# A change to a kernel

A Trainium2 kernel in Tile. Each change is traced through the code before it is run; then its result is given, and at the end why.

## The inputs

From the reference program:

~~~python
kernel_name = 'mk_adj_resnorm_d1_adj_64_67bb22'
def setup_inputs(seed: int = 0):
    np.random.seed(seed)
    _w = jnp.asarray
    def _rec_inputs():
        import jax
        import jax.numpy as jnp
        _gk = jax.random.key(seed)
        x = -0.000929 + 1 * jax.random.normal(jax.random.fold_in(_gk, 1), (8, 2048, 64), jnp.float32)
        _w = (1.0 + jnp.arange(2048, dtype=jnp.float32)) ** -0.5
        _w = _w / _w.mean()
        _pij = jnp.clip(0.00390625 * _w[:, None] * _w[None, :], 0.0, 1.0)
        _a = jax.random.uniform(jax.random.fold_in(_gk, 2), (2048, 2048)) < _pij
        adj = _a.astype(jnp.int32)
        return x, adj
    x, adj = _rec_inputs()
    def _L0_gnn_setup():
        import jax, jax.numpy as jnp
        import numpy as np
        NEG = -1e+16
        LN_EPS = 1e-05
        def _gat_layer(h, mask, b):
            scores = jnp.einsum('...nd,...md->...nm', h, h)
            scores = jnp.where(mask, scores, NEG)
            attn = jax.nn.softmax(scores, axis=-1)
            return jnp.einsum('...nm,...md->...nd', attn, h) + b
        key = jax.random.key(seed)
        ks = jax.random.split(key, 6)
        B, N, C, H, D = (8, 2048, 64, 4, 64)
        x = jax.random.normal(ks[0], (B, N, C), dtype=jnp.float32)
        graph = jax.random.randint(ks[1], (N, N), 0, 2, dtype=jnp.int32)
        bnd_h = float(np.sqrt(6.0 / (C + D)))
        Wh = jax.random.uniform(ks[2], (H, D, C), jnp.float32, -bnd_h, bnd_h)
        bh = jnp.zeros((H, D), jnp.float32)
        bnd_o = float(np.sqrt(6.0 / (H * D + D)))
        Wo = jax.random.uniform(ks[3], (D, H * D), jnp.float32, -bnd_o, bnd_o)
        bo = jnp.zeros((D,), jnp.float32)
        gamma = jnp.ones((D,), jnp.float32)
        beta = jnp.zeros((D,), jnp.float32)
        return {'x': x, 'graph': graph, 'Wh': Wh, 'bh': bh, 'Wo': Wo, 'bo': bo, 'gamma': gamma, 'beta': beta}
    _L0_gnn_all = _L0_gnn_setup()
    _L0_gnn_in = {k: v for k, v in _L0_gnn_all.items() if k in ('Wh', 'bh', 'Wo', 'bo', 'gamma', 'beta', )}
    del _L0_gnn_all
    return {
        "x": x,
        "adj": adj,
        "L0_gnn_Wh": _L0_gnn_in["Wh"],
        "L0_gnn_bh": _L0_gnn_in["bh"],
        "L0_gnn_Wo": _L0_gnn_in["Wo"],
        "L0_gnn_bo": _L0_gnn_in["bo"],
        "L0_gnn_gamma": _L0_gnn_in["gamma"],
        "L0_gnn_beta": _L0_gnn_in["beta"],
    }
~~~

## The kernel

This version passes the check below. Parts that the changes do not touch are left out, as marked.

~~~python
from contextlib import ExitStack
import math
import concourse.bass as bass
import concourse.tile as tile
from concourse import mybir
from concourse.masks import make_identity
from concourse._compat import with_exitstack
F32 = mybir.dt.float32
I32 = mybir.dt.int32
BF16 = mybir.dt.bfloat16
U8 = mybir.dt.uint8
U16 = mybir.dt.uint16
AF = mybir.ActivationFunctionType
OP = mybir.AluOpType
# ... lines 15 to 20 left out
BASE = 59
SET = 13
# ... lines 23 to 28 left out
def general_kernel(ctx: ExitStack, tc: tile.TileContext, x, adj, Wh, bh, Wo, bo, gamma, beta, out):
    nc = tc.nc
    B, N, C = x.shape
    H, D, _ = Wh.shape
    P = 128
    NB = N // P
    GI = 2
    GR = GI * P
    NG = NB // GI
    HP = H // 2
    HALF = N // 2
    const = ctx.enter_context(tc.tile_pool(name="const", bufs=1))
# ... lines 41 to 45 left out
    def slot(dtype, name):
        return epool.tile([P, N], dtype, tag="e", name=name)
# ... lines 48 to 50 left out
    def evacuate(dst, src):
        turn[0] += 1
        if turn[0] % 2:
            nc.scalar.copy(dst, src)
        else:
            nc.vector.tensor_copy(dst, src)
    ident = const.tile([P, P], F32, name="ident")
    make_identity(nc, ident)
# ... lines 59 to 72 left out
    def transpose_x(bp, st):
        xT[bp] = big.tile([P, N], F32, tag="xT", name=f"xT{bp}", bufs=2)
        for c in range(N // 512):
            p = bank(f"px{bp}_{c}")
            for k in range(4):
                nc.tensor.transpose(p[:, k * P:(k + 1) * P],
                                    st[:, 4 * c + k].rearrange("p b d -> p (b d)"), ident)
# ... lines 80 to 94 left out
    for q in range(HP):
        nc.tensor.transpose(pw[:, q * P:(q + 1) * P], wst[:, q].rearrange("p r c -> p (r c)"), ident)
        nc.tensor.transpose(pw[:, 256 + q * D:256 + (q + 1) * D], wos[:, q * P:(q + 1) * P], ident[:D, :D])
# ... lines 98 to 101 left out
    h2T = big.tile([P, N], F32, name="h2T")
# ... lines 103 to 105 left out
    def load_mask(r):
# ... lines 107 to 109 left out
        nc.vector.tensor_tensor(diag, diag, ident, OP.add)
        bias[r] = const.tile([P, N], BF16, name=f"bias{r}")
        nc.gpsimd.tensor_scalar(bias[r], st, 0.0, NEG, OP.is_le, OP.mult)
    class Unit:
# ... lines 114 to 117 left out
        def prepare(self):
# ... lines 119 to 123 left out
            n, rows = self.n, slice(self.b2 * C, (self.b2 + 1) * C)
            w = whT[rows, self.hp * P:(self.hp + 1) * P]
            xt = xT[self.bp]
            self.hT = big.tile([P, N], F32, tag="hT", name=f"hT{n}")
            for c in range(N // 512):
                p = bank(f"ph{n}_{c}")
                nc.tensor.matmul(p, w, xt[rows, c * 512:(c + 1) * 512], start=True, stop=True)
                evacuate(self.hT[:, c * 512:(c + 1) * 512], p)
            self.hN = hNs[n % 2]
            for c in range(NB // 4):
                p = bank(f"pn{n}_{c}")
                for k in range(4):
                    m = 4 * c + k
                    nc.tensor.matmul(p[:, k * P:(k + 1) * P], xt[rows, m * P:(m + 1) * P], w,
# ... lines 138 to 141 left out
        def scores(self, g, step):
            n = self.n
            i, half = divmod(step, 2)
            r = g * GI + i
            if half == 0:
# ... lines 147 to 152 left out
            for c in range(HALF // 512):
                for j in range(2):
                    rows = slice(j * D, (j + 1) * D)
                    c0 = half * HALF + c * 512
                    nc.tensor.matmul(ps[j][:, c * 512:(c + 1) * 512], self.hT[rows, r * P:(r + 1) * P],
                                     self.hT[rows, c0:c0 + 512], start=True, stop=True)
            cols = slice(half * HALF, (half + 1) * HALF)
            for j in range(2):
                e, mx = self.E[g, i, j]
                nc.vector.tensor_tensor_reduce(
                    out=e[:, cols], in0=ps[j], in1=bias[r][:, cols], scale=-1.0,
                    scalar=mx[:, 0:1] if half else FMAX, op0=OP.add, op1=OP.min,
                    accum_out=mx[:, half:half + 1])
                if half:
                    nc.scalar.activation(e, e, AF.Exp, bias=mx[:, 1:2], scale=-1.0)
        def values(self, g, between):
            n = self.n
            O = [psum.tile([P, GR], F32, tag=f"o{j}", name=f"o{n}_{g}_{j}", bufs=1) for j in range(2)]
            def turned(m):
                p = bank(f"pt{n}_{g}_{m}")
                for j in range(2):
                    for i in range(GI):
                        k = (j * GI + i) * P
                        nc.tensor.transpose(p[:, k:k + P], self.E[g, i, j][0][:, m * P:(m + 1) * P], ident)
# ... lines 177 to 179 left out
                else:
                    nc.scalar.copy(t, p)
# ... lines 182 to 196 left out
            lo, hi = slice(0, D), slice(D, 2 * D)
# ... lines 198 to 204 left out
            nc.vector.tensor_scalar(z, z, b, None, OP.add)
            nc.vector.scalar_tensor_tensor(z, z, SLOPE, z, OP.mult, OP.max)
            return lambda: self.finish(g, z) if self.second else self.project(g, z)
        def project(self, g, z):
            p = bank(f"pp{self.n}_{g}")
            w = woT[:, self.hp, :]
            rows = slice(self.b2 * D, (self.b2 + 1) * D)
# ... lines 212 to 224 left out
        def finish(self, g, z):
            n, K = self.n, 2 * GI
            p = bank(f"pf{n}_{g}")
            for i in range(GI):
                nc.tensor.transpose(p[:, i * P:(i + 1) * P], z[:, i * P:(i + 1) * P], ident)
                r = (g * GI + i) * P
                nc.tensor.transpose(p[:, GR + i * P:GR + (i + 1) * P], xT[self.bp][:, r:r + P], ident)
            rows = p.rearrange("p (s k d) -> p s k d", s=2, d=D)
            y = work.tile([P, K, D], F32, tag="y", name=f"y{n}_{g}", bufs=2)
            def norm(src, tag):
                st = small.tile([P, 4, K], F32, tag="st", name=f"st{n}_{g}_{tag}", bufs=2)
                sq = work.tile([P, K, D], F32, tag="rz", name=f"sq{n}_{g}_{tag}")
                nc.vector.tensor_reduce(st[:, 0, :], src, AX.X, OP.add)
# ... lines 238 to 240 left out
                nc.vector.tensor_reduce(st[:, 1, :], sq, AX.X, OP.add)
                nc.vector.tensor_scalar(st[:, 2, :], st[:, 1, :], 1.0 / D, EPS, OP.mult, OP.add)
# ... lines 243 to 260 left out
    todo = [(u, g) for u in units for g in range(NG)]
# ... lines 262 to 264 left out
    for k, (u, g) in enumerate(todo):
# ... lines 266 to 277 left out
        if u.second and u.bp + 1 < B // 2:
            if g == NG - 5:
                xst = load_x(u.bp + 1)
            if g == NG - 3:
# ... lines 282 to 292 left out
def fast_kernel(ctx: ExitStack, tc: tile.TileContext, x, adj, Wh, bh, Wo, bo, gamma, beta, out, flag):
    nc = tc.nc
    B, N, C = x.shape
    H, D, _ = Wh.shape
    P = 128
    NB = N // P
    Q = B // 2
    HP = H // 2
    K1 = D + 1
    PW = 2 * K1
    ROW = Q * PW
    PO = 2 * (D + 1)
    NS = (N - BASE) // SET
    NG = (NS + 1) // 2
    M = SET * H
    GM = 2 * Q * SET
# ... lines 309 to 311 left out
    NR = (NS + FIRST - 1) // FIRST
    HALFN = N // 2
    NHB = (NS + S10 - 1) // S10
    assert NS * SET == N - BASE and HUB % 4 == 0 and BASE <= HUB <= 64 and NS % S10 == 0 and (NS - ROT) % S10 == 0
    def firsts(s0, n):
        while n > 0:
            a = (s0 + ROT) % NS
            w = min(n, NS - a)
            yield s0, BASE + a, w
            s0, n = s0 + w, n - w
    def spans(p0, n):
        for a, b, shift in ((0, BASE, 0), (BASE, BASE + NS - ROT, ROT), (BASE + NS - ROT, BASE + NS, ROT - NS), (BASE + NS, N, 0)):
# ... lines 324 to 326 left out
    def set0(g):
        return min(2 * g, NS - 2)
    def quad(m):
        s0 = min(4 * m, NS - 2)
        return s0, min(4, NS - s0)
    const = ctx.enter_context(tc.tile_pool(name="const", bufs=1))
    dram = ctx.enter_context(tc.tile_pool(name="scratch", bufs=1, space=bass.MemoryType.DRAM))
    stage = ExitStack()
    early = stage.enter_context(tc.tile_pool(name="early", bufs=1))
# ... lines 336 to 342 left out
    def half(k):
        return slice(k * 64, (k + 1) * 64)
    def rows_tile(name):
        return rowp.tile([P, Q, PW], F32, tag="rows", name=name)
    def sums(p):
        return slice(p * K1, (p + 1) * K1)
    nc.scalar.preload_act_table_set("natural_log_exp_and_others")
    ident = const.tile([P, P], F32, name="ident")
    make_identity(nc, ident)
    identb = const.tile([P, P], BF16, name="identb")
    nc.vector.tensor_copy(identb, ident)
# ... lines 354 to 356 left out
    gram = early.tile([P, H, P], F32, name="gram")
# ... lines 358 to 360 left out
    bob = early.tile([P, 2, D], F32, name="bob")
    gam = const.tile([P, D], F32, name="gam")
    bet = const.tile([P, D], F32, name="bet")
    table1 = dram.tile([N, ROW], F32, name="table1")
    table2 = dram.tile([N, ROW], F32, name="table2")
    NV = (NS + 7) // 8
    rall = const.tile([P, NG + 2, 8], F32, name="rall")
    rall2 = const.tile([P, NV + 1, 8], F32, name="rall2")
    xT = early.tile([P, Q, N], F32, name="xT")
    own = const.tile([P, Q, NS * SET], F32, name="own")
    ownh = const.tile([P, 2, 2 * HUB], F32, name="ownh")
    keysi = const.tile([P, NS], I32, name="keysi")
    index = const.tile([P, NS], I32, name="index")
    mask = const.tile([P, NS, M], U8, name="mask")
# ... lines 375 to 395 left out
    in_round = [min(FIRST, NS - FIRST * r) for r in range(NR)]
# ... lines 397 to 401 left out
    for r in range(2):
        nc.sync.dma_start(out=wnat[half(r)], in_=Wh.rearrange("h d c -> d h c"))
# ... lines 404 to 410 left out
    for k in range(2):
        nc.gpsimd.dma_start(out=bob[:, k, :], in_=bo.partition_broadcast(P))
# ... lines 413 to 417 left out
    nc.gpsimd.memset(gram, 0.0)
# ... lines 419 to 421 left out
    def make_powers():
        nc.gpsimd.memset(powers, 0.0)
        d = powers[:, :3 * (32 + S10)].rearrange("p (g c) -> p g c", g=3)[:, :, :S10]
        for k in range(SET):
            nc.gpsimd.affine_select(out=d, in_=d, pattern=[[0, 3], [-1, S10]], base=-S10 * k, channel_multiplier=1,
                                    compare_op=OP.not_equal, fill=float(N << k))
# ... lines 428 to 435 left out
        for h in range(2):
# ... lines 437 to 439 left out
            for at, node, n_ in spans(BASE, NS):
                nc.vector.memset(number[64:65, h, (node - h + 1) // 2:(node + n_ - h + 1) // 2], float(at - node))
    def weights():
        pw = two("pw")
        for h in range(H):
            for r in range(2):
                w = wnat[half(r), h, :]
                nc.tensor.matmul(pw[half(r), r, h * D:(h + 1) * D], w, w, start=True, stop=True)
                nc.tensor.matmul(pw[half(r), r, (H + h) * D:(H + h + 1) * D], w, ident[half(r), half(r)],
                                 start=True, stop=True)
        for r in range(2):
            nc.vector.tensor_copy(gram[half(r), :, half(r)], pw[half(r), r, :H * D].rearrange("c (h e) -> c h e", h=H))
            nc.scalar.copy(whT[half(r), :], pw[half(r), r, H * D:])
        po = two("po")
        for hp in range(HP):
            nc.tensor.matmul(po[:, 0, hp * D:(hp + 1) * D], wos[:, hp * P:(hp + 1) * P], ident[:D, :D], start=True, stop=True)
        nc.vector.tensor_copy(woT.rearrange("p q d -> p (q d)"), po[:, 0, :HP * D])
    def turn(tp, rows):
        for q in range(Q):
            nc.tensor.transpose(tp[:, q * P:(q + 1) * P], rows[:, q, 1:1 + P], ident)
    def leaky(cat, n, name):
        z = work.tile([P, HP, 2, n], F32, tag="z", name=name, bufs=3)
        for hp in range(HP):
            nc.scalar.activation(z[:, hp], cat[:, :, hp * n:(hp + 1) * n], AF.Identity, bias=bhp[:, hp:hp + 1], scale=1.0)
# ... lines 464 to 467 left out
    def project(ot, cat, n):
        for hp in range(HP):
            for s in range(2):
                for j in range(2):
                    h = 2 * hp + j
                    nc.tensor.matmul(cat[half(j), s, hp * n:(hp + 1) * n], whT[half(s), h * D:(h + 1) * D],
                                     ot[half(s), h, :], start=True, stop=True)
    spare = own.bitcast(BF16).rearrange("p q n -> p (q n)")
    hubm = spare[:HUB, :N]
    hubs = spare[:HUB, N:N + NS * SET]
# ... lines 478 to 495 left out
    def hub_sets(b):
        return b * S10, min(S10, NS - b * S10)
    def hub_by_sets(c):
        k = slice(c * SET // 4, (c + 1) * SET // 4)
        nc.scalar.copy(hubs.rearrange("n (s k) -> n s k", k=SET)[:, :, k],
                       hubm[:, BASE:].rearrange("n (k s) -> n s k", s=NS)[:, :, k])
# ... lines 502 to 514 left out
    def hub_columns():
        py = two("pyh")
        for t in range(2):
            for h in range(H):
                nc.tensor.matmul(py[:, t, h * 2 * HUB:(h + 1) * 2 * HUB], gram[:, h, :],
# ... lines 520 to 522 left out
    def turn_x(i):
        tp = two(f"px{i}")
        turn(tp[:, 0, :], xrow[i])
        nc.scalar.copy(xT[:, :, i * P:(i + 1) * P], tp[:, 0, :].rearrange("c (q n) -> c q n", q=Q))
    def hub_scores(i, t):
        sp = two(f"sh{i}_{t}")
        for k in range(2):
            for p in range(2):
                for r in range(2):
                    nc.tensor.matmul(sp[half(r), p, k * HW:(k + 1) * HW],
                                     xT[half(p), 2 * t + k, i * P + r * 64:i * P + (r + 1) * 64],
                                     yh[half(p), t, k * HW:(k + 1) * HW], start=True, stop=True)
# ... lines 535 to 540 left out
    def hub_values(i, t):
        for v in range(2):
            for k in range(2):
                for p in range(2):
                    for u in range(2):
                        c0 = (2 * p + k) * HW + (2 * v + u) * HV
                        nc.tensor.matmul(hubo[t][half(u), v, k * PO + p * K1:k * PO + (p + 1) * K1], es[t][:, c0:c0 + 64],
                                         xrow[i][:, 2 * t + k, sums(p)], start=(i == 0 and k == 0 and p == 0),
                                         stop=(i == NB - 1), skip_group_check=True)
    def hub_end(t):
        op = hubo[t][:, :, :2 * PO].rearrange("a v (k c) -> a v k c", k=2)
        r = rall[:, NG + t, :].rearrange("a (v k p) -> a v k p", v=2, k=2)
# ... lines 553 to 558 left out
    def hub_later(t, new):
        n = 2 * HUB
        osb = hub_osb[t]
        def turn_back():
            pt = bank[0]
            for v in range(2):
                for k in range(2):
                    nc.tensor.transpose(pt[:, (2 * v + k) * P:(2 * v + k + 1) * P], osb[:, v, k, :], ident)
            ot = held["oth", t] = work.tile([P, H, n], F32, tag="ot", name=f"otbh{t}")
            nc.scalar.copy(ot.rearrange("c h (w n) -> c h w n", w=8),
                           pt.rearrange("c (w n) -> c w n", w=8)[:, :, :HV].rearrange("c w (n h) -> c h w n", h=H))
        def through_heads():
            cat = new(f"cath{t}", "C")
            project(held.pop(("oth", t)), cat, n)
            z = held["zh", t] = leaky(cat, n, f"zh{t}")
            leak(z)
        def to_table():
            z = held.pop(("zh", t))
            ph = new(f"hh{t}", "S")
            for p in range(2):
                for hp in range(HP):
                    v = z[:, hp, p, :].rearrange("d (v k m) -> d k v m", v=2, k=2)
                    nc.tensor.matmul(ph[half(p), 0, :n], woT[:, hp, :], v, start=(hp == 0), stop=(hp == HP - 1))
            nc.vector.tensor_copy(ownh[:, t, :], ph[:, 0, :n])
            nc.tensor.transpose(ph[:n, 1, :P], ownh[:, t, :], ident)
            r = rowts[t]
            nc.vector.tensor_tensor(r[:n, 1:1 + P], ph[:n, 1, :P], bob[:n].rearrange("n p d -> n (p d)"), OP.add)
            dst = table2[:BASE, :].rearrange("n (q c) -> q n c", q=Q)
# ... lines 587 to 594 left out
    byset = adj[BASE:, :].rearrange("(k s) m -> k s m", s=NS)
    def load_adj(r, t, m):
        s0 = FIRST * r + S10 * t
        ns = min(S10, NS - s0)
# ... lines 599 to 609 left out
        if m == 1:
# ... lines 611 to 613 left out
            for h in range(2):
# ... lines 615 to 622 left out
                assert c + w <= NS
                ones_at(a[:np_, h, :7 * NS].rearrange("p (k c) -> p k c", c=NS)[:, 1:, c:c + w], [[-2 * ns, 6], [-2, w]], -2 * ns - f)
                n0 = BASE + NS + s0
# ... lines 626 to 628 left out
                ones_at(a[:np_, h, c:c + 6 * NS].rearrange("p (k c) -> p k c", c=NS)[:, :, :w], [[-2 * ns, 6], [-2, w]], -ns - f)
    def powers_of(ns, g):
        return powers[:ns * SET, g * 32:(g + 1) * 32]
    def keep_keys(dst, pk):
        w = HALFN // (SEG // 2)
        nc.scalar.copy(dst.rearrange("p (j q) -> p j q", q=w), pk.rearrange("p b c -> p (b c)").rearrange("p (q j) -> p j q", q=w))
    def make_keys(r, t3, new):
# ... lines 636 to 648 left out
        part = slice(2 * t3 * 32, (2 * t3 + 2) * 32)
        keep_keys(keys[r % 2][part, :], pk[part])
    def pick(r):
# ... lines 652 to 675 left out
        def slots():
            nc.vector.tensor_copy(over[:, 2 * r + 1:2 * r + 2], best[:, P - 1:P])
            pb = two(f"pb{r}")[:, 0, :] if r == 0 else bank[0]
            nc.tensor.transpose(pb[:, :P], best, ident)
            for c, a, n in runs:
                nc.vector.tensor_copy(keysi[:, a:a + n], pb[:, c:c + n])
            t = work.tile([P, 14, SET], I32, tag="member", name=f"spare{r}").rearrange("p s k -> p (s k)")
            nc.vector.tensor_scalar(index[:, s0:s0 + n_r], keysi[:, s0:s0 + n_r], N - 1, None, OP.bitwise_and)
            nc.vector.tensor_scalar(t[:, :n_r], keysi[:, s0:s0 + n_r], float(N), float(N), OP.is_lt, OP.mult)
            nc.vector.tensor_tensor(index[:, s0:s0 + n_r], index[:, s0:s0 + n_r], t[:, :n_r], OP.add)
        slots.turns = True
        todo.append(slots)
        def members(a, b):
            def job():
                w = b - a
                t = work.tile([P, 14, SET], I32, tag="member", name=f"member{a}")
                nc.vector.tensor_tensor(t[:, :w], keysi[:, a:b].unsqueeze(2).to_broadcast([P, w, SET]),
                                        bits.unsqueeze(1).to_broadcast([P, w, SET]), OP.bitwise_and)
                nc.vector.tensor_scalar(mask[:, a:b, :].rearrange("p s (k h) -> p (s k) h", h=H),
                                        t[:, :w].rearrange("p s k -> p (s k)").unsqueeze(2).to_broadcast([P, w * SET, H]),
                                        0.0, 255.0, OP.is_equal, OP.mult)
            return job
        for a in range(s0, s0 + n_r, 14):
            todo.append(members(a, min(a + 14, s0 + n_r)))
            todo[-1].later = a >= 14
        return todo
    rows = {}
# ... lines 703 to 713 stand in the diff
        s0, w = quad(m)
        t = held["x", m] = work.tile([P, 2 * GM], F32, tag="xo", name=f"xo{m}", bufs=2)
        src = xT[:, :, BASE:].rearrange("c q (k s) -> c s q k", s=NS)[:, s0:s0 + w]
        nc.gpsimd.tensor_copy(t[:, :w * Q * SET].rearrange("c (s q k) -> c s q k", s=w, q=Q), src)
# ... lines 718 to 729 stand in the diff
        for j in range(2):
            for q in range(Q):
                for p in range(2):
                    for r in range(2):
                        nc.tensor.matmul(sp[half(r), p, (q * 2 + j) * M:(q * 2 + j + 1) * M], xt[half(p), j, q, half(r)],
                                         y[half(p), (j * Q + q) * M:(j * Q + q + 1) * M], start=True, stop=True)
    def weigh(g, sp):
        e = es[g % 2]
        nc.vector.tensor_tensor(e[:, :16 * M].rearrange("p (a q n) -> p a q n", a=2, q=Q),
                                sp[:, :, :8 * M].rearrange("p a (q n) -> p a q n", q=Q),
                                mask[:, set0(g):set0(g) + 2, :].rearrange("p s n -> p (s n)").unsqueeze(1).unsqueeze(1)
                                .to_broadcast([P, 2, Q, 2 * M]), OP.subtract)
    def lift(g):
        e = es[g % 2]
        nc.scalar.activation(e[:, :16 * M], e[:, :16 * M], AF.Exp, bias=shifts[:, 0:1], scale=1.0)
    OQ = 256
    RC = 64 + M
    def values(g, op):
        e = es[g % 2]
        rw = [rows.pop((1, 2 * g + j)) for j in range(2)]
        for q in range(Q):
            for j in range(2):
                for p in range(2):
                    c0 = (p * 8 + q * 2 + j) * M
                    o0 = q // 2 * OQ + q % 2 * (D + 2) + p
                    nc.tensor.matmul(op[half(p), j, o0:o0 + K1], e[:, c0:c0 + 64], rw[j][:, q, sums(p)], start=True, stop=True)
    def invert(g, op):
        v = op.rearrange("a j (k c) -> a (j k) c", k=2)[:, :, :2 * (D + 2)].rearrange("a w (s c) -> a w s c", s=2)
        osb = held["o", g] = work.tile([P, 4, 2, D], F32, tag="osb", name=f"osb{g}")
        r = rall[:, g, :].rearrange("a (w s) -> a w s", w=4)
        for p in range(2):
# ... lines 761 to 767 stand in the diff
            nc.tensor.transpose(turned(op)[:, w, :], osb[:RC, w].rearrange("a s c -> a (s c)"), ident[:RC, :RC])
    def keep_values(g, op):
        ot = held["ot", g] = work.tile([P, H, GM], F32, tag="ot", name=f"otb{g}")
        v = turned(op)
        for p in range(2):
            nc.scalar.copy(ot.rearrange("c h (p w n) -> c p h w n", p=2, w=4)[:, p],
                           v[:, :, p * 64:p * 64 + M].rearrange("c w (n h) -> c h w n", h=H))
    def second_maps(g, ph):
        z = held.pop(("z", g))
        for hp in range(HP):
            for p in range(2):
                src = z[:, hp, :, p * 4 * SET:(p + 1) * 4 * SET].rearrange("k s (w n) -> k s w n", w=4)
                dst = ph[half(p), :].rearrange("k (w s n) -> k s w n", w=4, s=2)
                nc.tensor.matmul(dst, woT[:, hp, :], src, start=(hp == 0), stop=(hp == HP - 1))
    def keep_own(g, ph):
        t = held["own", g] = work.tile([P, GM], F32, tag="own", name=f"own{g}")
        nc.vector.tensor_copy(t, ph)
# ... lines 785 to 796 stand in the diff
    xbs = [early.tile([P, 8, D], F32, name="xb")]
    table3 = dram.tile([NV + 1, P, 8 * D], F32, name="table3")
    def nodes(v, ap, tile):
        four = tile.rearrange("(t n) b d -> n t b d", n=32)
        for a in range(2):
            s = 8 * v + 4 * a
            w = min(4, NS - s)
            if w <= 0:
                continue
            for t in range(4):
                p0 = t * 32 + a * SET
                rest = ap[2 * (t % 2) + t // 2::4, BASE:, :].rearrange("f (k s) c -> k f s c", s=NS)[1:, :, s:s + w, :]
                yield (tile[p0 + 1:p0 + SET].rearrange("p (f w) c -> p f (w c)", f=2)[:, :, :w * D],
                       rest.rearrange("k f s c -> k f (s c)"))
            for s1, node, n in firsts(s, w):
                for t in range(2):
                    k0 = s1 - s
                    yield (four[a * SET][2 * t:2 * t + 2].rearrange("u (f w) c -> u f (w c)", f=2)[:, :, k0 * D:(k0 + n) * D],
                           ap.rearrange("(f u v) n c -> v u f (n c)", f=2, u=2)[t, :, :, node * D:(node + n) * D])
    def load_own(v):
        t = xbs[v % len(xbs)]
        if v == NV:
            for p in range(2):
                nc.sync.dma_start(out=t[p * 64:p * 64 + HUB, :Q], in_=x[p::2, :HUB, :].rearrange("q n c -> n q c"))
# ... lines 821 to 823 left out
    def add_beta(v):
        t = xbs[v % len(xbs)]
        nc.gpsimd.tensor_tensor(t, t, bet.unsqueeze(1).to_broadcast([P, 8, D]), OP.add)
        nc.sync.dma_start(out=table3[v], in_=t.rearrange("p b d -> p (b d)"))
    todo = {}
    def more(n):
        for _ in range(n):
            if pieces:
                load_adj(*pieces.pop(0))
# ... lines 833 to 844 left out
    def some(n):
        for _ in range(n):
            if picks:
                picks.pop(0)()
# ... lines 849 to 854 left out
    for i in range(NB):
# ... lines 856 to 864 left out
        if i == 9:
            nc.gpsimd.memset(rall[:, NG:, :], 1.0)
            nc.gpsimd.memset(rall2, 1.0)
            for k in range(SET):
                nc.gpsimd.memset(bits[:, k:k + 1], N << k)
# ... lines 870 to 893 left out
    for g in range(2):
        cat = two(f"cat_{g}")
        columns(g, cat)
        keep_columns(g, cat)
    hub_values(*pend)
    assert saved == NB
    rest = [job for job in picks if getattr(job, "later", False)]
    for job in picks:
        if job not in rest:
            job()
    LOOK = 5
    for g in range(LOOK - 2):
        for j in range(2):
            gather(table1, 2 * g + j, 1, rows_tile)
    for t in range(2):
        hub_end(t)
    for e in es:
        nc.vector.memset(e[:, 16 * M:16 * M + 64 - M], 1.0)
    begin.close()
    psumk = ctx.enter_context(tc.tile_pool(name="psumk", bufs=1, space=bass.MemoryType.PSUM))
    bank = [psumk.tile([P, 512], F32, name=f"bank{k}") for k in range(2)]
    begin = ExitStack()
    psum1 = begin.enter_context(tc.tile_pool(name="psum1", reuse_waits="tile", bufs=1, space=bass.MemoryType.PSUM))
    def one(name, tag):
        return psum1.tile([P, 2, 512], F32, tag=tag, name=name)
# ... lines 919 to 926 stand in the diff
    ownb = share[3][:, :Q * 2 * HUB].rearrange("c (q p n) -> c q p n", q=Q, p=2)
    linked = maskh[:, 1:10, :].rearrange("p m n -> p (m n)")[:, :NS * SET].rearrange("p (s k) -> p s k", k=SET)
    def spread_own(u):
        w = len(sets[u])
        for p in range(2):
            src = own[half(p), :, sets[u][0] * SET:(sets[u][0] + w) * SET]
            nc.scalar.copy(bd[u % 3][half(p), :w, :, 16 * p:16 * p + SET], src.rearrange("c q (k n) -> c k q n", k=w))
    def clear_own():
        nc.vector.memset(ownb, 0.0)
        for p in range(2):
            nc.vector.tensor_copy(ownb[half(p), :, p, :], ownh[half(p)].rearrange("c t (k n) -> c (t k) n", k=2))
    def clear_ends():
# ... lines 939 to 946 stand in the diff
    oh2 = bank[1]
    def hub_block(k, t):
        b = hub_order[k]
        rows["h", k] = t
        n = BASE if b == NHB else hub_sets(b)[1] * SET
        s0 = b * S10
        src = table2[:BASE, :] if b == NHB else table2[BASE:, :].rearrange("(k s) c -> s k c", s=NS)[s0:s0 + n // SET]
        nc.sync.dma_start(out=t.rearrange("n q c -> n (q c)")[:n], in_=src)
    def hub_scores2(k, sp):
        b = hub_order[k]
        n = BASE if b == NHB else hub_sets(b)[1] * SET
        held["sh", k] = sp
        for q in range(Q):
            if b == NHB:
                keys = ownh[:, q // 2, q % 2 * HUB:q % 2 * HUB + n]
            else:
                keys = own[:, q, b * S10 * SET:b * S10 * SET + n]
            nc.tensor.matmul(sp[:n, q * 2 * HUB:(q + 1) * 2 * HUB], keys, ownb[:, q, :, :].rearrange("c p n -> c (p n)"),
                             start=True, stop=True)
    def hub_lift2(k):
        b = hub_order[k]
        n = BASE if b == NHB else hub_sets(b)[1] * SET
        sp = held.pop(("sh", k))
        e = esh[k % 2]
        m = maskh[:n, 0, :].rearrange("p (k h) -> p k h", h=H)[:, :, 0] if b == NHB else maskt[:n, b, :]
        nc.vector.tensor_tensor(e[:n, :Q * 2 * HUB].rearrange("p (a n) -> p a n", a=2 * Q),
                                sp[:n, :Q * 2 * HUB].rearrange("p (a n) -> p a n", a=2 * Q),
                                m.unsqueeze(1).to_broadcast([n, 2 * Q, HUB]), OP.subtract)
        nc.scalar.activation(e[:n, :Q * 2 * HUB], e[:n, :Q * 2 * HUB], AF.Exp, bias=shifts[:n, 1:2], scale=1.0)
    def hub_values2(k):
        b = hub_order[k]
        first, last = k == 0, k == NHB
        n = BASE if b == NHB else hub_sets(b)[1] * SET
        e = esh[k % 2]
        rw = rows.pop(("h", k))
        for q in range(Q):
            for p in range(2):
                c0 = (2 * q + p) * HUB
                nc.tensor.matmul(oh2[half(p), q * W2 + p:q * W2 + p + K1], e[:n, c0:c0 + 64], rw[:n, q, sums(p)],
                                 start=(first and q == 0), stop=last, skip_group_check=True)
    def hub_step(k, sp):
        if k <= NHB:
            hub_scores2(k, sp)
            hub_lift2(k)
# ... lines 991 to 997 stand in the diff
    slow = hub_later(0, one) + hub_later(1, one)
    for i in range(-3, NG + 3):
        if 0 <= i + 1 < NG:
            sp = one(f"s{i + 1}", "S")
            scores(i + 1, sp)
            weigh(i + 1, sp)
        if i >= 1 and slow and len(slow) % 3:
            slow.pop(0)()
# ... lines 1006 to 1012 stand in the diff
        if 0 <= i + 2 < NG:
            t = held["T", 1, i + 2] = work.tile([P, 2, 512], F32, tag="xTg", name=f"xTg{i + 2}", bufs=3)
            for k in range(2):
                nc.scalar.copy(t[:, k, :], bank[k])
        if 0 <= i + 1 < NG:
# ... lines 1018 to 1028 stand in the diff
        if NG - LOOK <= i < NG - 1:
            for j in range(2):
                k = 2 * (i - NG + LOOK) + j
                hub_block(k, rows_tile(f"gh{k}"))
        if i + 6 < NG and i % 2 == 0 and i >= -2:
            own_rows((i + 6) // 2)
        if i >= 54 and i % 2 == 0 and ahead_of_second:
            ahead_of_second.pop(0)()
        if 0 <= (i - 30) // 2 <= NV:
            (add_beta if i % 2 else load_own)((i - 30) // 2)
        if 0 <= i - 1 < NG:
            leak(held["z", i - 1])
        if i >= 0:
            if turns():
                some(1)
            if slow and len(slow) % 3 == 0:
                slow.pop(0)()
            more(1)
            if todo3 and i == todo3[0][0]:
                r = todo3.pop(0)[1:]
                make_keys(*r, late_two)
                if r == (1, 1):
# ... lines 1051 to 1054 left out
            if not picks and not todo3 and done < NS:
                picks = pick(2)
                done = NS
            assert i + 1 + LOOK >= NG or set0(i + 1 + LOOK) + 1 < ready
        if 0 <= i - 2 < NG:
            second_maps(i - 2, ph)
        if 0 <= i - 3 < NG:
            second_rows(i - 3, pr)
        if 2 <= i + 4 < NG + NG % 2:
            columns(i + 4, cat)
        if 0 <= i - 2 < NG:
            keep_own(i - 2, ph)
        if 0 <= i - 3 < NG:
            keep_rows(i - 3, pr)
# ... lines 1069 to 1071 left out
        if 2 <= i + 4 < NG + NG % 2:
            keep_columns(i + 4, cat)
        if 0 <= i + 3 < NG:
            turn(bank[0], rows[1, 2 * (i + 3)])
        if 0 <= i < NG:
            turn_values(i, op)
            keep_values(i, op)
        if 0 <= i + 3 < NG:
            turn(bank[1], rows[1, 2 * (i + 3) + 1])
        if NG - 3 <= i < NG:
            hub_step(i - NG + 3, bank[0])
    for k in range(3, 9):
        hub_step(k, one(f"sh{k}", "OSC"[k % 3])[:, 0, :])
    assert not picks and not pieces and not todo3 and done == NS and not ahead_of_second
    begin.close()
    stage.close()
    late = ctx.enter_context(tc.tile_pool(name="late", reuse_waits="tile", bufs=2))
    psum2 = ctx.enter_context(tc.tile_pool(name="psum2", reuse_waits="tile", bufs=1, space=bass.MemoryType.PSUM))
    def bank2(name, tag, bufs=1):
        return psum2.tile([P, 2, 512], F32, tag=tag, name=name, bufs=bufs)
    xts = [late.tile([P, 2, 512], F32, name=f"xts{k}", bufs=1) for k in range(4)]
    hrows = [late.tile([P, Q, PW], F32, name=f"hrows{k}", bufs=1) for k in range(6)]
    rowt2 = [late.tile([P, Q, PW], F32, name=f"rows2_{k}", bufs=1) for k in range(RING)]
    turned_e = psum2.tile([P, 512], F32, name="turned_e", bufs=1)
# ... lines 1096 to 1102 stand in the diff
    for k in range(6):
        hub_block(8 + k, hrows[k])
    for u in range(LEAD):
        gathers(u)
    def scores2(u):
# ... lines 1108 to 1114 stand in the diff
        e = held["E", u] = late.tile([P, 4, P], F32, tag="eT", name=f"eT{u}", bufs=2)
        nc.scalar.activation(e[:, :w], sp[:, :w], AF.Exp, bias=shifts[:, 1:2], scale=1.0)
    def turn_scores(u):
        w = len(sets[u])
        e = held.pop(("E", u))
        te = turned_e.rearrange("p (k n) -> p k n", k=4)
        for k in range(w):
            nc.tensor.transpose(te[:, k, :], e[:, k, :], ident)
        held["te", u] = te
    def keep_scores(u, a):
        w = len(sets[u])
        te = held.pop(("te", u))
        on = linked[:, sets[u][0]:sets[u][0] + w, :]
        nc.vector.tensor_tensor(es2[a][:, :, :w, a * SET:(a + 1) * SET], te.rearrange("p k (b n) -> p b k n", n=16)[:, :, :w, :SET],
                                on.unsqueeze(1).to_broadcast([P, 2 * Q, w, SET]), OP.mult)
    def values2(op, sets, e, a, more):
        for k, s in enumerate(sets):
            rw = rows.pop((2, s))
            for f in range(2):
                for t in range(4):
                    q, p = 2 * f + t % 2, t // 2
                    nc.tensor.matmul(op[t * 32:(t + 1) * 32, f, k * W2 + p:k * W2 + p + K1], e[:, 2 * q + p, k, :],
                                     rw[:, q, sums(p)], start=(a == 0 and k == 0), stop=(k >= more), skip_group_check=True,
                                     tile_position=(0, t * 32))
    acts = []
    def catch_up():
        while acts:
            acts.pop(0)()
    def norm(name, i, vals, dens, nb, store):
# ... lines 1144 to 1154 left out
        def first():
            r = rall2[:, i, :nb]
            for p in range(2):
                nc.vector.reciprocal(r[half(p)] if len(dens.shape) < 4 else r[half(p)].rearrange("p (f w) -> p f w", f=2),
                                     dens[half(p), ..., p * K1])
# ... lines 1160 to 1164 left out
        def mean(k):
            def job():
                nc.vector.tensor_reduce(st[:, k, :], y, AX.X, OP.add)
            return job
        def centre(k):
# ... lines 1170 to 1172 left out
            def job():
                nc.vector.scalar_tensor_tensor(y, col(st[:, k, :]), -1.0 / D, y, OP.mult, OP.add)
                acts.append(square)
            return job
        def var(k):
            def root():
                v = roots[k]
                nc.scalar.activation(v, v, AF.Ln, bias=shifts[:, 2:3], scale=1.0 / D)
                nc.scalar.activation(v, v, AF.Exp, scale=-0.5)
            def job():
                roots[k] = late.tile([P, 8], F32, tag="var", name=f"var{k}_{name}", bufs=6)[:, :nb]
                nc.vector.tensor_reduce(roots[k], sqs.pop(k), AX.X, OP.add)
                acts.append(root)
            return job
        def scale(k):
            nc.vector.tensor_tensor(y, y, col(roots[k]), OP.mult)
        def again():
            scale(0)
            nc.vector.tensor_tensor(y, y, row(gam), OP.mult)
            nc.vector.tensor_tensor(y, y, xr[:, :nb], OP.add)
        def end():
            scale(1)
            store(y)
        return [([first], []), ([act, mean(0), centre(0)], []), ([], [var(0)]), ([], [again]),
                ([mean(1), centre(1)], []), ([], [var(1)]), ([], [end])]
    def norm_sets(v, op):
# ... lines 1199 to 1205 stand in the diff
    def norm_hub(op):
        def store(y):
            for p in range(2):
                nc.sync.dma_start(out=out[p::2, :BASE, :].rearrange("q n c -> n q c"), in_=y[p * 64:p * 64 + BASE])
        view = op[:, :4 * W2].rearrange("p (q c) -> p q c", q=Q)
        return norm("h", NV, view[:, :, 1:1 + D], view, Q, store)
    jobs = {}
    def spread(u, parts, ahead=True):
        for k, part in enumerate(parts):
            for t in range(2):
                at = jobs.setdefault((u + k, t), [])
                if k == 0 and ahead:
                    at[:0] = part[t]
                else:
                    at.extend(part[t])
    def work_on(u, t):
        for job in jobs.pop((u, t), ()):
            job()
# ... lines 1224 to 1233 stand in the diff
        nc.vector.tensor_reduce(tot[:, 2 * k:2 * k + 1], f, AX.X, OP.add)
        nc.vector.tensor_reduce(tot[:, 2 * k + 1:2 * k + 2], f, AX.X, OP.min)
        nc.vector.tensor_scalar(tot[:, 2 * k:2 * k + 1], tot[:, 2 * k:2 * k + 1], math.exp(-LOG_LOW), None, OP.is_lt)
        nc.vector.tensor_scalar(tot[:, 2 * k + 1:2 * k + 2], tot[:, 2 * k + 1:2 * k + 2], math.exp(-LOG_TOP), None, OP.is_gt)
    def lists_fit():
        nc.vector.tensor_reduce(tot[:, 4:5], over, AX.X, OP.max)
        nc.vector.tensor_scalar(tot[:, 4:5], tot[:, 4:5], float(N), None, OP.is_lt)
    def in_limits():
        nc.vector.tensor_reduce(tot[:, 5:6], tot[:, 0:5], AX.X, OP.min)
        pf = bank1("pf")
        nc.tensor.matmul(pf[0:1, 0:1], tot[:, 5:6], ones, start=True, stop=True)
        fl = late.tile([1, 1], I32, name="fl", bufs=1)
# ... lines 1246 to 1269 stand in the diff
            if k <= NHB + 1:
                hub_step(k, bank1(f"sh{k}") if k <= NHB else None)
                if 8 <= k - 1 and k + 5 <= NHB:
                    hub_block(k + 5, hrows[(k - 1 - 8) % 6])
                if k == NHB + 1:
                    spread(u + 2 - u % 2, norm_hub(oh2))
                k += 1
        if u + 3 < NU:
            turn2(u + 3, sets[u + 3][:2])
        if 0 <= u + 2 < NU:
            scores2(u + 2)
        catch_up()
        if u + 3 < NU:
            turn2(u + 3, sets[u + 3][2:])
        work_on(u, 1)
        if 3 <= u + 3 < NU:
            spread_own(u + 3)
        if u == -2:
            range_of(0, rall)
            lists_fit()
        if u == NU:
            range_of(1, rall2)
            in_limits()
    assert not jobs and not acts
# ... lines 1294 to 1324 left out
~~~

## The check

Each version is built for the chip and then run in the instruction-level simulator with its race detector on. The run must end, and the outputs must be finite and agree with the reference within bounds. A version can fail by a data race, a semaphore race, a deadlock, NaN or inf, wrong values, a read of memory that it has not written, or a refusal by the build. The simulator fills memory that was never written with NaN and refuses most reads of bytes that still belong to an earlier tile. Tile gives a tile its slot at its first write; tiles of one tag take their slots in the order in which the code first writes them, while other ready work may be reordered; a deadlock over slots is found when the kernel is built.

## Change 1, to the kernel above

~~~diff
--- before.py
+++ after.py
@@ -703,11 +703,15 @@
     held = {}
     LEAD = 9
     RING = 4 * LEAD
+    def place(s):
+        return (s + 1) % NS
+    def pair(s):
+        return 0 if s == NS - 1 else (s + 2) // 2
     def gather(table, s, layer, new):
         t = rows[layer, s] = new(f"g{layer}_{s}")
         if layer == 1:
             s = set0(s // 2) + s % 2
-        bound = {} if layer == 2 and s < RING else dict(bounds_check=N - 1, oob_is_err=False)
+        bound = {} if layer == 2 and place(s) < RING else dict(bounds_check=N - 1, oob_is_err=False)
         nc.gpsimd.indirect_dma_start(out=t.rearrange("n q c -> n (q c)"), out_offset=None, in_=table,
                                      in_offset=bass.IndirectOffsetOnAxis(ap=index[:, s:s + 1], axis=0), **bound)
     def own_rows(m):
@@ -718,12 +722,12 @@
     def columns(g, cat):
         n = quad(g // 2)[1] * Q * SET
         for k in range(2):
-            nc.tensor.matmul(cat[:, k, 2 * GM:2 * GM + n], gram[:, g % 2 * 2 + k, :], held["x", g // 2][:, :n], start=True, stop=True)
+            nc.tensor.matmul(cat[:, k, :n], gram[:, g % 2 * 2 + k, :], held["x", g // 2][:, :n], start=True, stop=True)
     def keep_columns(g, cat):
         n = quad(g // 2)[1] * Q * SET
         if g % 2 == 0:
             held["y", g // 2] = work.tile([P, 2 * GM, H], F32, tag="yg", name=f"y{g // 2}", bufs=2)
-        nc.scalar.copy(held["y", g // 2][:, :n, g % 2 * 2:g % 2 * 2 + 2], cat[:, :, 2 * GM:2 * GM + n].rearrange("p a n -> p n a"))
+        nc.scalar.copy(held["y", g // 2][:, :n, g % 2 * 2:g % 2 * 2 + 2], cat[:, :, :n].rearrange("p a n -> p n a"))
     def scores(g, sp):
         xt = held.pop(("T", 1, g)).rearrange("c j (q n) -> c j q n", q=Q)
         y = held["y", g // 2][:, g % 2 * GM:(g % 2 + 1) * GM, :].rearrange("p n h -> p (n h)")
@@ -761,7 +765,7 @@
             nc.vector.reciprocal(r[half(p)], v[half(p), :, :, p * K1])
         nc.vector.tensor_tensor(osb, v[:, :, :, 1:K1], r.unsqueeze(3).to_broadcast([P, 4, 2, D]), OP.mult)
     def turned(op):
-        return op.rearrange("a j (k c) -> a (j k) c", k=2)[:, :, :RC]
+        return op.rearrange("a j (k c) -> a (j k) c", k=2)[:, :, 2 * (D + 2):2 * (D + 2) + RC]
     def turn_values(g, op):
         osb = held.pop(("o", g))
         for w in range(4):
@@ -785,12 +789,10 @@
         nc.gpsimd.tensor_copy(own[:, :, set0(g) * SET:(set0(g) + 2) * SET].rearrange("c q (j n) -> c j q n", j=2),
                               t.rearrange("c (j q n) -> c j q n", j=2, q=Q))
     def second_rows(g, pr):
-        t = held.pop(("own", g))
-        for p in range(2):
-            nc.tensor.transpose(pr[:, p, :], t[half(p)], ident[half(p), half(p)])
+        nc.tensor.transpose(pr, held.pop(("own", g)), ident)
     def keep_rows(g, pr):
         r = rowts[g % 4]
-        nc.vector.tensor_tensor(r[:GM, 1:1 + P].rearrange("n (p d) -> n p d", p=2), pr, bob[:GM], OP.add)
+        nc.vector.tensor_tensor(r[:GM, 1:1 + P], pr, bob[:GM].rearrange("n p d -> n (p d)"), OP.add)
         dst = table2[BASE:, :].rearrange("(n s) (q c) -> s q n c", s=NS, q=Q)
         for j in range(2):
             (nc.scalar if j and g >= NG - 2 else nc.sync).dma_start(out=dst[set0(g) + j], in_=r[j * Q * SET:(j + 1) * Q * SET])
@@ -919,8 +921,10 @@
     def late_two(name):
         return one(name, "S")
     NU = (NS + 3) // 4
-    sets = [list(range(4 * u, min(4 * u + 4, NS))) for u in range(NU)]
-    assert NU % 2 == 1
+    sets = [[NS - 1]] + [list(range(4 * u, 4 * u + 4)) for u in range(NU - 1)]
+    assert NS % 8 == 1
+    def side(u):
+        return (u - 1) % 2 if u else 0
     bd = [t.rearrange("p (k q n) -> p k q n", k=4, q=Q) for t in (share[2][:, :512], share[2][:, 512:], share[4])]
     es2 = [t.rearrange("p (b k n) -> p b k n", b=2 * Q, k=4) for t in share[:2]]
     esh = [share[5][:, k * 488:(k + 1) * 488] for k in range(2)]
@@ -939,8 +943,10 @@
         for k in range(2):
             nc.vector.memset(esh[k][:, Q * 2 * HUB:], 1.0)
         nc.vector.memset(es2[0][:, :, :, 2 * SET:], 1.0)
+        nc.vector.memset(es2[0][:, :, :1, SET:2 * SET], 1.0)
     def link():
-        nc.vector.tensor_scalar(index[:, :RING], index[:, :RING], N - 1, None, OP.bitwise_and)
+        for k in (slice(0, RING - 1), slice(NS - 1, NS)):
+            nc.vector.tensor_scalar(index[:, k], index[:, k], N - 1, None, OP.bitwise_and)
         nc.vector.tensor_scalar(linked, mask.rearrange("p s (k h) -> p s k h", h=H)[:, :, :, 0], 0.0, None, OP.is_equal)
     W2 = D + 2
     hub_order = [NHB] + list(range(NHB))
@@ -991,7 +997,7 @@
         if 0 < k <= NHB + 1:
             hub_values2(k - 1)
     ahead_of_second = ([clear_own] + [lambda t=t: nc.vector.memset(t, 0.0) for t in bd + es2] + [clear_ends, link] +
-                       [lambda u=u: spread_own(u) for u in range(3)])
+                       [lambda u=u: spread_own(u) for u in range(1, 3)])
     picks = rest
     ready, done = FIRST, FIRST
     todo3 = [(1, 1, 1), (10, 2, 0), (14, 2, 1)]
@@ -1006,7 +1012,7 @@
         cat = one(f"cat{i}", "C") if i <= NG else None
         if i > NG:
             cat = one(f"cat{i}", "S" if i == NG + 1 else "C")
-        pr = cat[:GM, :, 4 * GM:4 * GM + D]
+        ph, pr = cat[:, 0, 384:384 + GM], cat[:GM, 1, 384:512]
         if 0 <= i - 1 < NG:
             project(held.pop(("ot", i - 1)), cat, GM)
             held["z", i - 1] = leaky(cat, GM, f"z{i - 1}")
@@ -1018,11 +1024,8 @@
             lift(i + 1)
         if 0 <= i < NG:
             op = one(f"o{i}", "O")
-            ph = op[:, 0, 2 * (D + 2):2 * (D + 2) + GM]
             values(i, op)
             invert(i, op)
-        if i >= NG:
-            ph = cat[:, 0, 2 * GM:3 * GM]
         if 0 <= i + LOOK < NG and i > -3:
             for j in range(2):
                 gather(table1, 2 * (i + LOOK) + j, 1, rows_tile)
@@ -1096,7 +1099,7 @@
     def bank1(name):
         return psum2.tile([P, 512], F32, tag="T", name=name, bufs=3)
     def rows2(name):
-        return rowt2[int(name[3:]) % RING]
+        return rowt2[place(int(name[3:])) % RING]
     def gathers(u):
         for s in sets[u]:
             gather(table2, s, 2, rows2)
@@ -1108,7 +1111,7 @@
         w = len(sets[u])
         sp = bank[0].rearrange("p (k n) -> p k n", k=4)
         for k, s in enumerate(sets[u]):
-            xt = held["T", 2, s // 2].rearrange("c j (q n) -> c j q n", q=Q)
+            xt = held["T", 2, pair(s)].rearrange("c j (q n) -> c j q n", q=Q)
             for q in range(Q):
                 nc.tensor.matmul(sp[q * 32:(q + 1) * 32, k, :], bd[u % 3][:, k, q, :], xt[:, s % 2, q, :], start=True, stop=True,
                                  tile_position=(0, q * 32))
@@ -1199,7 +1202,7 @@
         w = min(4, NS - 8 * v)
         def store(y):
             for k, (src, dst) in enumerate(nodes(v, out, y)):
-                queue = nc.sync if v < NV - 1 else (nc.sync, nc.scalar, nc.gpsimd)[k % 3]
+                queue = nc.sync if v != NV - 2 else (nc.sync, nc.scalar, nc.gpsimd)[k % 3]
                 queue.dma_start(out=dst, in_=src)
         view = op[:, :, :4 * W2].rearrange("p f (w c) -> p f w c", w=4)[:, :, :w]
         return norm(f"s{v}", v, view[:, :, :, 1:1 + D], view, 2 * w, store)
@@ -1224,10 +1227,10 @@
     def turn2(u, part):
         for s in part:
             if s % 2 == 0:
-                held["T", 2, s // 2] = xts[s // 2 % 4]
+                held["T", 2, pair(s)] = xts[pair(s) % 4]
             tp = bank1(f"t2_{s}")
             turn(tp, rows[2, s])
-            nc.scalar.copy(xts[s // 2 % 4][:, s % 2, :], tp)
+            nc.scalar.copy(xts[pair(s) % 4][:, s % 2, :], tp)
     tot = late.tile([P, 8], F32, name="tot", bufs=1)
     def range_of(k, r):
         f = r.rearrange("p g k -> p (g k)")
@@ -1246,24 +1249,25 @@
         nc.vector.tensor_scalar(fl, pf[0:1, 0:1], P - 0.5, None, OP.is_lt)
         nc.sync.dma_start(out=flag, in_=fl)
     k = 9
+    spread_own(0)
     for u in range(-3, NU + 6):
         if 0 <= u < NU:
-            a = u % 2
+            a = side(u)
             if a == 0:
                 op = bank2(f"o2_{u}", "O")
-            values2(op, sets[u], es2[a], a, len(sets[u + 1]) if a == 0 and u + 1 < NU else 0)
+            values2(op, sets[u], es2[a], a, len(sets[u + 1]) if a == 0 and u else 0)
             if u + LEAD < NU:
                 gathers(u + LEAD)
-            if a == 1 or u == NU - 1:
-                parts = norm_sets(u // 2, op)
+            if u == 0:
+                nc.vector.memset(es2[0][:, :, :1, SET:2 * SET], 0.0)
+            if a == 1 or u == 0:
+                parts = norm_sets((u - 1) // 2 if u else NV - 1, op)
                 for job in parts[0][0]:
                     job()
                 spread(u + 1, parts[1:], False)
         if 0 <= u + 1 < NU:
             turn_scores(u + 1)
-            a = (u + 1) % 2
-            if u + 2 == NU:
-                nc.vector.memset(es2[a][:, :, :len(sets[u + 1]), SET:2 * SET], 1.0)
+            a = side(u + 1)
             keep_scores(u + 1, a)
         work_on(u, 0)
         for _ in range(2 if u == -3 else 1):
~~~

### Trace

**1. Hunks in order.**
- `place` and `pair` are new; `gather` tests `place(s) < RING`.
- `columns`/`keep_columns` move to `cat[:, k, :n]`.
- `turned` moves to columns 132 onward of each 256-column half of `op`.
- `second_rows`/`keep_rows` use one 128-row transpose.
- `sets` puts set NS-1 first; `side` is new.
- `clear_ends` fills extra ones in `es2[0]`; `link` masks columns 0..RING-2 and NS-1 of `index`.
- `spread_own(0)` leaves the early list and runs after the first-layer loop.
- `ph` and `pr` become slices of `cat`.
- `rows2`, `scores2` and `turn2` use `place`/`pair`.
- The store-queue test, `side`, `norm_sets` numbering and memsets change in the last loop.

**2. Numbers.** NS = 1989/13 = 153, so NS % 8 = 1. NG = 77, M = 52, GM = 104, RC = 116, NU = 39, NV = 20, RING = 36. `sets[0]` = [152]; `sets[u]` = 4(u-1)..4(u-1)+3, so `sets[38]` = 148..151. Every set appears once.

**3. Row ring.** `place(152)` = 0 and `place(0)` = 1. The lead gathers u = 0..8 take slots 0..32. At u = 0, `gathers(9)` takes places 33..36, so set 35 lands in slot 0 after `values2` read set 152 there. At u = 1 places 37..40 reuse slots 1..4, just read. Unbounded gathers are sets 0..34 and 152, exactly the columns `link` masks. Bounded ones reuse slots fully written before. No unwritten row is exposed.

**4. Does masking column 152 early hurt layer 1?** `link` is entry 7 of the early list, so i = 68. The layer-1 gather of set 152 comes at i + LOOK = 76, i = 71, and sees indices below N. It fetches a real row of `table1` where it formerly skipped. `weigh` subtracts the 255 mask for those entries before `Exp`, so such a row has negligible weight. The job lines that finish index column 152 are partly left out, but `link` also reads all of `mask`, whose member jobs follow the `slots` job in each round's list.

**5. Columns of `cat` (two banks of 512).** `project` writes 0..207 of both banks; `columns` writes at most 208 columns in the same place. Does it destroy values still needed? `leaky` reads `cat[:, :, hp * n:(hp + 1) * n]` earlier in program order, and `columns(i + 4, cat)` overwrites the same bytes, so Tile orders the write after that read. `ph` is bank 0, 384..487; `pr` is bank 1, 384..511. Neither meets 0..207.

**6. Written bits in bank 0.** `second_maps` accumulates hp = 0 then 1 with `start` on the first; `project` and `columns` use `start=True` in that bank. The Trainium skill's PSUM page states that such a start clears the bits over the whole bank in the written quadrants, so one falling between hp 0 and 1 would lose a partial sum. In program order none does: `project`, then all of `second_maps`, then `second_rows` (bank 1), then `columns`. Both hp halves read the same finished `z` of i-2, so nothing printed makes hp = 1 ready later than hp = 0. `project` also precedes `leaky`, whose ACT reads of bank 0 come before `second_maps` writes it. A remaining risk is the scheduler, but no line shows an interleaving.

**7. `turned`.** Columns 132..247 of a 256-wide half fit. Values occupy 0..131, and `ph` no longer lives in `op`. `keep_values` reads up to 64 + 52 = 116, within RC.

**8. One transpose.** `held["own"]` is [128, 104]; output `pr` is [104, 128] and the identity is 128 square. Column p*64 + d matches the old `pr[:, p, d]`, and the rearranged `bob` has the same order. The range of i reaches 79, where `cat` is still assigned under "S" or "C".

**9. `pair` and `xts`.** Set 152 maps to 0; sets 0,1 to 1; 150,151 to 76. Set u uses pairs 2u-1 and 2u. `turn2(u + 3)` writes pairs 2u+5 and 2u+6, whose slots belonged to set u+1, already scored one trip earlier. For u = 0 only half 0 is written, and only 152 % 2 = 0 is read.

**10. `bd`.** `spread_own(0)` runs before the last loop, with `own` complete; `scores2(0)` follows at u = -2. `spread_own(3)` reuses `bd[0]` at u = 0, after it. The shorter early list has ten entries, i = 54..72, so its final assertion is met.

**11. `es2` and sides.** u = 0 and u = 1 both use `es2[0]`. At u = 0, columns 0..12 come from `keep_scores`, 13..25 of k = 0 are ones from `clear_ends` (placed after the zero memsets), and 26..31 are ones. No denominator is zero. After `values2(0)` the memset returns 13..25 to zero, then `keep_scores(1, 0)` is issued. Thus u = 1 adds nothing into the second half. The next pairs are (1,2), ..., (37,38); each odd u starts a new `op`.

**12. `norm_sets`.** u = 0 gives v = 19, w = min(4, 153 - 152) = 1, matching set 152. u = 2 gives v = 0 (sets 0..7); u = 38 gives v = 18 (144..151). The last parts run at u = 39..44, and the loop ends at 44.

**13. Do norm tiles overlap more beside the hub?** k = 18 is reached at u = 5, so the hub starts at 6. Set norms now start on even u. At u = 6 the live ones are those from 0, 2, 4, 6 and the hub: five. Formerly at u = 7 they were 1, 3, 5, 7 and the hub: five. Squares alive peak at three both ways (u = 7 and 10). The allocation lines are left out, but demand has not risen; the tail is looser, since 37 and 38 no longer both start a norm.

**14. Weighing.** The index permutation, rings, padding ones and PSUM columns all close. The riskiest new access is `columns` reusing `project`'s bytes and bank beside `ph`; it closes on the earlier `leaky` read and on the program order that puts `columns` after both halves of `second_maps`. The forecast is that the version should pass, with scheduling in the shared bank as the main doubt.

Verdict before the run: it passes the check (chance of passing: 82 in 100).

### Result

The version passed the check. It also gave the right result on a Trainium2 chip.

## Why change 1 passed

A near version read memory that it had not written, or went out of bounds:

~~~text
RuntimeError: Attempt to read data for sbuf tensor own_103 (id: 24) accessed memory that's partially uninitialized
~~~

From that version to this one:

~~~diff
--- before.py
+++ after.py
@@ -706,4 +706,6 @@
     def place(s):
         return (s + 1) % NS
+    def pair(s):
+        return 0 if s == NS - 1 else (s + 2) // 2
     def gather(table, s, layer, new):
         t = rows[layer, s] = new(f"g{layer}_{s}")
@@ -996,5 +998,5 @@
             hub_values2(k - 1)
     ahead_of_second = ([clear_own] + [lambda t=t: nc.vector.memset(t, 0.0) for t in bd + es2] + [clear_ends, link] +
-                       [lambda u=u: spread_own(u) for u in range(3)])
+                       [lambda u=u: spread_own(u) for u in range(1, 3)])
     picks = rest
     ready, done = FIRST, FIRST
@@ -1110,5 +1112,5 @@
         sp = bank[0].rearrange("p (k n) -> p k n", k=4)
         for k, s in enumerate(sets[u]):
-            xt = held["T", 2, place(s + 1) // 2].rearrange("c j (q n) -> c j q n", q=Q)
+            xt = held["T", 2, pair(s)].rearrange("c j (q n) -> c j q n", q=Q)
             for q in range(Q):
                 nc.tensor.matmul(sp[q * 32:(q + 1) * 32, k, :], bd[u % 3][:, k, q, :], xt[:, s % 2, q, :], start=True, stop=True,
@@ -1226,8 +1228,8 @@
         for s in part:
             if s % 2 == 0:
-                held["T", 2, place(s + 1) // 2] = xts[place(s + 1) // 2 % 4]
+                held["T", 2, pair(s)] = xts[pair(s) % 4]
             tp = bank1(f"t2_{s}")
             turn(tp, rows[2, s])
-            nc.scalar.copy(xts[place(s + 1) // 2 % 4][:, s % 2, :], tp)
+            nc.scalar.copy(xts[pair(s) % 4][:, s % 2, :], tp)
     tot = late.tile([P, 8], F32, name="tot", bufs=1)
     def range_of(k, r):
@@ -1248,4 +1250,5 @@
         nc.sync.dma_start(out=flag, in_=fl)
     k = 9
+    spread_own(0)
     for u in range(-3, NU + 6):
         if 0 <= u < NU:
~~~

The easiest place to break was the staging of set 152. `sets[0]` is now `[NS - 1]`, so `spread_own(0)` reads columns 1976 to 1988 of `own` for every q. Those columns come only from group 76: `set0(76)` = 151, and the copy into `own` reads the tile that `keep_own(76)` fills at i = 78.

The near version kept `spread_own(u) for u in range(3)` in `ahead_of_second`. That call was ninth in a list popped on even i from 54, so it was issued at i = 70, eight trips too early. It precedes the write in program order, and here nothing makes it depend on that later write. The message names `own` as partially uninitialized; it names no instruction, but of the lines that differ only the `spread_own` ones read `own`. The others, `pair(s)` for `place(s + 1) // 2`, pick the same `xts` tile for every set: they differ only for set 151, as 76 and 0, and 76 % 4 = 0. The reader is therefore `spread_own(0)`. "Partially" fits, since `hubs`, through `spare`, puts bytes into these columns of `own` for q = 0 alone.

This version lists `range(1, 3)`, whose sets 0 to 7 are long written, and calls `spread_own(0)` just before the last loop, after group 76 and before `scores2(0)` at u = -2. The deciding rule is the check's refusal to read unwritten memory, together with the code's own order. The chip result is a separate run that was also right.

The trace in hindsight. The forecast was right. Step 10 decided it: "`spread_own(0)` runs before the last loop, with `own` complete". It did not count that group 76 is kept at i = 78, against i = 70 for the old list position. Step 4 leaned on left-out job lines, and step 13 on left-out tile allocations and the left-out value of `S10`, which sets `NHB`; step 6 left the scheduler's order in the shared bank open. The passing run settles that doubt for the schedule built here, and the right chip result agrees.

To carry over. When a change moves the last work unit to the front of a second phase, count the trip at which the first phase writes that unit, and check that every staging read of that unit issued ahead of the second phase comes after it.
